# A change to a kernel

A Trainium2 kernel in raw Bass. Each change is traced through the code before it is run; then its result is given, and at the end why.

## The kernel

This version passes the check below. Parts that the changes do not touch are left out, as marked.

~~~python
from contextlib import ExitStack
import concourse.bass as bass
# ... lines 3 to 8 stand in the diff
P = 128
EPS = 1e-5
def xattn_moe(nc, x, ctx_t, w_qkv, w_o, b_qk, b_v, b_o, wg, bg, w1, b1, w2, b2, out):
    NB, S, D = x.shape
    KEYS = ctx_t.shape[1] // NB
    KPAD = KEYS + KEYS % 2
    H, DH = 16, 8
    G, J = 4, 4
    QUAD = 4
    QT, QK = QUAD * S, QUAD * KEYS
    NQ = NB // QUAD
    HH = H // 2
    E, R = b2.shape[1], wg.shape[1] // b2.shape[1]
    FC = b1.shape[1] // E
    T = NB * S // 2
    TG = T // P
    STEPS = E * FC
    RS = 2 * STEPS
    HALF = 512
# ... lines 28 to 33 stand in the diff
        def sem(name):
            return stack.enter_context(nc.semaphore(name))
        ident = sb("ident", [P, P])
        wqkv = sb("wqkv", [P, 3, D])
        wqkv_hi = sb("wqkv_hi", [P, 3, D], F32R)
        wqkv_lo = sb("wqkv_lo", [P, 3, D], F32R)
        wo = sb("wo", [P, D])
        bqk = sb("bqk", [P, 2])
        bv = sb("bv", [KEYS, D])
        bo = sb("bo", [P, D])
        head_mask = sb("head_mask", [P, J])
        wgs = sb("wgs", [P, R * E])
        bgs = sb("bgs", [P, R * E])
        w1_hi = sb("w1_hi", [P, STEPS * P], F32R)
        w1_lo = sb("w1_lo", [P, STEPS * P], F32R)
        w2_hi = sb("w2_hi", [P, STEPS * P], F32R)
# ... lines 50 to 115 stand in the diff
        s_y, s_stt, s_acc, s_chi, s_split = sem("s_y"), sem("s_stt"), sem("s_acc"), sem("s_chi"), sem("s_split")
        s_tanh2 = sem("s_tanh2")
        s_gl, s_gate, s_arg, s_tanh, s_cw = sem("s_gl"), sem("s_gate"), sem("s_arg"), sem("s_tanh"), sem("s_cw")
        s_cwp, s_cwt, s_row, s_cwb = sem("s_cwp"), sem("s_cwt"), sem("s_row"), sem("s_cwb")
        s_ftp, s_fin, s_out = sem("s_ftp"), sem("s_fin"), sem("s_out")
        logit = sb("logit", [P, TG, E])
        hi2 = sb("hi2", [P, TG, 2])
        lo2 = sb("lo2", [P, TG, 2])
# ... lines 124 to 130 left out
        tanh = sb("tanh", [P, TG, E])
        cw = sb("cw", [P, P])
        cw_t = sb("cw_t", [E * TG, P])
        ps_h = ps[:, 0:4].rearrange("p (s b) c -> p s (b c)", s=2)
        ps_y = ps[:, 4:6]
        block = stack.enter_context(nc.Block())
        def wait_apart(eng, semaphore, value):
            eng.wait_ge(semaphore, value)
# ... lines 139 to 145 stand in the diff
            sp.dma_start(w1s.rearrange("p (e f) -> p e f", e=E), w1.rearrange("e h f -> h e f")).then_inc(s_in_f, 16)
            for dst, src in ((wgs[:], wg), (bgs[:], bg[None, :].to_broadcast([P, R * E])), (b1s[:], b1), (b2s[:], b2)):
                sp.dma_start(dst, src).then_inc(s_in_f, 16)
            sp.dma_start(w2s.rearrange("p (c h) -> p c h", h=D), w2.rearrange("(c p) h -> p c h", p=P)).then_inc(s_in_w2, 16)
            def row(n):
                sp.wait_ge(s_cwt, n + 1)
                sp.dma_start(cw_row, cw_t[:]).then_inc(s_row, 16)
            row(0)
            with sp.Fori(0, R - 1) as r:
# ... lines 155 to 157 left out
            for t in range(2):
                for i in range(2):
                    n = 2 * t + i
                    sp.wait_ge(s_fin, n + 1)
                    sp.dma_start(out.rearrange("b s d -> s b d")[:, 4 * n:4 * n + 4],
                                 xb[:, 4 * n:4 * n + 4]).then_inc(s_out, 16)
            sp.wait_ge(s_out, 64)
        @block.gpsimd
        def _(pool):
            nc.gpsimd.memset(ident[:], 0.0).then_inc(s_pool, 1)
            nc.gpsimd.memset(later[:], 0.0).then_inc(s_pool, 1)
# ... lines 169 to 175 stand in the diff
            nc.gpsimd.memset(cw[:], 0.0).then_inc(s_pool, 1)
            for e in range(E):
# ... lines 178 to 195 stand in the diff
                    nc.gpsimd.tensor_tensor(k_slot[:, slot, part], k[:, one].bitcast(F32).to_broadcast([P, J, KPAD]),
                                            head_mask[:, :, None].to_broadcast([P, J, KPAD]), ALU.mult).then_inc(s_qk_slot, 1)
# ... lines 198 to 224 stand in the diff
            def spread(t, n):
                wait_apart(pool, s_row, 16 * (n + 1))
                nc.gpsimd.partition_broadcast(cw_all[:, t].rearrange("p e t -> p (e t)"), cw_row, P)\
                    .then_inc(s_cwb, 1)
            def accumulate(r, k):
                t, y = k // STEPS, 8 * r + k // FC
                pool.wait_ge(s_stt, 2 * y + 4)
                pool.wait_ge(s_acc, y + 2)
                nc.gpsimd.tensor_tensor(cur[:, t], cur[:, t], y_w[:, (k // FC) % 2], ALU.add).then_inc(s_acc, 1)
            def split(r, t):
                n = 2 * r + t
                wait_apart(pool, s_acc, 8 * r + 4 * t + 6)
                nc.gpsimd.tensor_copy(cur_hi[:, t], cur[:, t]).then_inc(s_chi, 1)
                pool.wait_ge(s_chi, n + 1)
                nc.gpsimd.tensor_tensor(cur_lo[:, t], cur[:, t], cur_hi[:, t].bitcast(F32), ALU.subtract)\
# ... lines 240 to 244 left out
                    if k == 31 and not last:
                        spread(0, 2 * r + 2)
                    accumulate(r, k)
                    if k % STEPS == STEPS - 1 and not last:
                        split(r, k // STEPS)
            spread(0, 0)
            with pool.Fori(0, R - 1) as r:
                round_(r, False)
# ... lines 253 to 276 stand in the diff
                    if not (last and n == 3):
# ... lines 278 to 292 stand in the diff
                    act.wait_ge(s_lo, m - 1)
                nc.scalar.activation(hid[:, c % 2], ps_h[:, c % 2], ACT.Gelu_apprx_tanh,
                                     bias=b1s[:, c:c + 1]).then_inc(s_gelu, 1)
                act.wait_ge(s_gelu, m + 1)
                nc.scalar.activation(hid_hi[:, c % RING], hid[:, c % 2], ACT.Copy).then_inc(s_hi, 1)
            def gate_tanh(n):
                act.wait_ge(s_arg, n + 1)
                nc.scalar.activation(tanh[:], arg[:], ACT.Tanh, scale=0.5).then_inc(s_tanh, 1)
# ... lines 301 to 306 left out
                    if k + LAG < RS or not last:
                        hidden(RS * r + k + LAG, (k + LAG) % STEPS)
            gate_tanh(0)
            for m in range(LAG):
                hidden(m, m)
            with act.Fori(0, R - 1) as r:
                round_(r, False)
# ... lines 314 to 363 stand in the diff
                nc.vector.tensor_reduce(top[:, half].rearrange("p (g j) -> p g j", j=J), score, AX_X, ALU.max).then_inc(s_top, 1)
                dve.wait_ge(s_top, u + 1)
                nc.vector.tensor_tensor(probs[:, half].rearrange("p (g j) k -> p g j k", j=J), score,
                                        top[:, half].rearrange("p (g j) -> p g j", j=J)[:, :, :, None].to_broadcast([P, 2, J, KEYS]),
# ... lines 368 to 403 stand in the diff
                ins.then_inc(s_gate, 1)
                dve.wait_ge(s_gate, GATE * n + i + 1)
            def gate_logits(n, r):
                dve.wait_ge(s_gl, n + 1)
                step(n, 0, nc.vector.tensor_tensor(
                    logit[:], ps[:, 6, 0:TG * E].rearrange("p (g e) -> p g e", e=E),
                    bgs[:, bass.ds(r * E, E)][:, None, :].to_broadcast([P, TG, E]), ALU.add))
# ... lines 411 to 417 left out
            def gate_args(n):
                step(n, 7, nc.vector.tensor_tensor(arg1[:], logit[:], v12[:, 0, :, None].to_broadcast([P, TG, E]), ALU.subtract))
                step(n, 8, nc.vector.tensor_tensor(arg[:], logit[:], v12[:, 3, :, None].to_broadcast([P, TG, E]), ALU.subtract))
                nc.vector.tensor_tensor(arg[:], arg[:], arg1[:], ALU.add).then_inc(s_arg, 1)
            def gate_beats(n):
                step(n, 9, nc.vector.tensor_tensor(
                    ge[:], logit[:, :, :, None].to_broadcast([P, TG, E, E]),
                    logit[:, :, None, :].to_broadcast([P, TG, E, E]), ALU.is_ge))
                step(n, 10, nc.vector.tensor_tensor(ge[:], ge[:], later[:], ALU.mult))
                step(n, 11, nc.vector.tensor_tensor(beat[:], ge[:], ge[:].rearrange("p g e j -> p g j e"), ALU.subtract))
            def gate_wins(n):
                step(n, 12, nc.vector.tensor_tensor(wins2[:], beat[:, :, :, 0:2], beat[:, :, :, 2:4], ALU.add))
                step(n, 13, nc.vector.tensor_tensor(wins[:], wins2[:, :, :, 0], wins2[:, :, :, 1], ALU.add))
                step(n, 14, nc.vector.tensor_tensor(wins[:], wins[:], wins_needed[:], ALU.is_ge))
            def gate_weights(n):
                dve.wait_ge(s_tanh, n + 1)
                nc.vector.tensor_scalar(tanh[:], tanh[:], 0.5, 0.5, ALU.mult, ALU.add).then_inc(s_tanh2, 1)
                dve.wait_ge(s_tanh2, n + 1)
                nc.vector.tensor_tensor(cw[:, 0:E * TG].rearrange("p (e g) -> p g e", e=E), tanh[:], wins[:],
                                        ALU.mult).then_inc(s_cw, 1)
            def gate_turned(n):
                dve.wait_ge(s_cwp, n + 1)
                nc.vector.tensor_copy(cw_t[:], ps[0:E * TG, 7, 0:P]).then_inc(s_cwt, 1)
            def hidden_low(m, c):
                dve.wait_ge(s_hi, m + 1)
                nc.vector.tensor_tensor(hid_lo[:, c % RING], hid[:, c % 2], hid_hi[:, c % RING].bitcast(F32),
                                        ALU.subtract).then_inc(s_lo, 1)
            def weigh(r, k):
# ... lines 446 to 449 left out
                for h in range(2):
                    nc.vector.scalar_tensor_tensor(
                        y_w[:, (k // FC) % 2, h * HALF:(h + 1) * HALF], ps_y[:, h], b2s[:, e:e + 1],
                        cw_all[:, t, e, h * HALF:(h + 1) * HALF], ALU.add, ALU.mult).then_inc(s_stt, 1)
            def finish(n):
                dve.wait_ge(s_ftp, n + 1)
                nc.vector.tensor_tensor(xb[:, 4 * n:4 * n + 4], ps[:, 6 + n % 2].rearrange("p (b d) -> p b d", d=D),
                                        x1[:, 4 * n:4 * n + 4], ALU.add).then_inc(s_fin, 1)
# ... lines 458 to 492 left out
            with dve.Fori(0, R - 1) as r:
                round_(r, False)
            round_(R - 1, True)
            finish(2)
            finish(3)
        @block.tensor
        def _(pe):
            def product(dst, w_hi, w_lo, a_hi, a_lo, start=True, stop=True):
                nc.tensor.matmul(dst, w_hi, a_lo, start=start, stop=False)
                nc.tensor.matmul(dst, w_lo, a_hi, start=False, stop=False)
# ... lines 503 to 522 stand in the diff
                if not (isinstance(u, int) and u < 2):
                    pe.wait_ge(s_sub, u - 1)
                for step, (qp, kp) in enumerate(((0, 1), (1, 0), (0, 0))):
                    for g in (2 * half, 2 * half + 1):
                        rows = slice(32 * g, 32 * g + 32)
                        last = nc.tensor.matmul(ps_score[:, g, 0:J * KPAD], q_slot[rows, slot, qp],
                                                k_slot[rows, slot, kp].rearrange("p j k -> p (j k)"),
                                                start=(step == 0), stop=(step == 2))
                last.then_inc(s_score, 1)
            def turn_probs(u, half):
                pe.wait_ge(s_exp, u + 1)
                if not (isinstance(u, int) and u < 1):
                    pe.wait_ge(s_pt, u)
                for i in range(HH):
                    last = nc.tensor.transpose(ps_pt[:, i], probs[:, half, i], ident[:])
                last.then_inc(s_ptp, 1)
            def values(u, b, half, slot):
                pe.wait_ge(s_pt, u + 1)
                if half == 0:
                    pe.wait_ge(s_v_slot, b + 1)
                    if not (isinstance(b, int) and b < 2):
# ... lines 544 to 559 stand in the diff
            pair(0, False)
            with pe.Fori(1, NB // 2 - 1) as p:
# ... lines 562 to 581 stand in the diff
                    last = nc.tensor.matmul(ps[:, 6, i * E:(i + 1) * E], cur[:, t, i * P:(i + 1) * P],
                                            wgs[:, bass.ds(r * E, E)], start=True, stop=True)
                last.then_inc(s_gl, 1)
            def turn_gate(n):
                pe.wait_ge(s_cw, n + 1)
                nc.tensor.transpose(ps[:, 7, 0:P], cw[:], ident[:]).then_inc(s_cwp, 1)
            def first(m, c, t, n, wait_slot=True):
# ... lines 589 to 592 left out
                w = slice(c * P, (c + 1) * P)
                for h in range(2):
                    cols = slice(h * HALF, (h + 1) * HALF)
                    last = product(ps_h[:, c % 2, cols], w1_hi[:, w], w1_lo[:, w], cur_hi[:, t, cols], cur_lo[:, t, cols])
                last.then_inc(s_w1, 1)
            def second(r, k):
                c, y = k % STEPS, 8 * r + k // FC
                pe.wait_ge(s_lo, RS * r + k + 1)
                w = slice(c * P, (c + 1) * P)
                for h in range(2):
                    if c % FC == 0:
                        pe.wait_ge(s_stt, 2 * y + h + 1)
                    cols = slice(h * HALF, (h + 1) * HALF)
                    last = product(ps_y[:, h], w2_hi[:, w], w2_lo[:, w], hid_hi[:, c % RING, cols],
                                   hid_lo[:, c % RING, cols], c % FC == 0, c % FC == FC - 1)
                if c % FC == FC - 1:
                    last.then_inc(s_y, 1)
            def turn_back(n):
                t = n // 2
                pe.wait_ge(s_acc, 8 * (R - 1) + 4 * t + 6)
                for i in range(4):
                    c = (n % 2) * 4 + i
                    last = nc.tensor.transpose(ps[:, 6 + n % 2, i * P:(i + 1) * P], cur[:, t, c * P:(c + 1) * P], ident[:])
                last.then_inc(s_ftp, 1)
            def round_(r, last):
                for k in range(RS):
# ... lines 619 to 631 left out
                    if a < RS:
                        first(RS * r + a, a % STEPS, a // STEPS, 2 * r + a // STEPS)
                    elif not last:
                        first(RS * r + a, a % STEPS, 0, 2 * r + 2)
            pe.wait_ge(s_fsplit, 2)
            gate(0, 0, 0)
            for m in range(LAG):
                first(m, m, 0, 0, wait_slot=(m >= 2))
            turn_gate(0)
            with pe.Fori(0, R - 1) as r:
# ... lines 642 to 645 left out
def kernel(x, ctx_1024, L0_xattn_wq, L0_xattn_bq, L0_xattn_wk, L0_xattn_bk, L0_xattn_wv, L0_xattn_bv, L0_xattn_wo,
# ... lines 647 to 652 left out
    D = x.shape[-1]
    ctx = np.asarray(ctx_1024)
    arrays = {
        "x": laid(x),
        "ctx_t": laid(ctx.reshape(-1, D).T),
        "w_qkv": laid(np.stack([np.asarray(w).T for w in (L0_xattn_wq, L0_xattn_wk, L0_xattn_wv)], axis=1)),
        "w_o": laid(np.asarray(L0_xattn_wo).T),
# ... lines 660 to 662 left out
        "wg": laid(np.asarray(L0_ffn_Wg).transpose(1, 0, 2).reshape(D, -1)),
        "bg": laid(np.asarray(L0_ffn_bg).reshape(-1)),
        "w1": laid(L0_ffn_W1),
        "b1": laid(np.asarray(L0_ffn_b1).reshape(-1, 128).T),
        "w2": laid(np.asarray(L0_ffn_W2).reshape(-1, D)),
        "b2": laid(np.asarray(L0_ffn_b2).T),
# ... lines 669 to 676 left out
~~~

## The check

Each version is built for the chip and then run in the instruction-level simulator with its race detector on. The run must end, and the outputs must be finite and agree with the reference within bounds. A version can fail by a data race, a semaphore race, a deadlock, NaN or inf, wrong values, a read of memory that it has not written, or a refusal by the build. The simulator fills memory that was never written with NaN and refuses most reads of bytes that still belong to an earlier tile.

## Change 1, to the kernel above

~~~diff
--- before.py
+++ after.py
@@ -3,6 +3,8 @@
 from concourse import mybir
 F32 = mybir.dt.float32
 F32R = mybir.dt.float32r
+BF16 = mybir.dt.bfloat16
+F16 = mybir.dt.float16
 ALU = mybir.AluOpType
 ACT = mybir.ActivationFunctionType
 AX_X = mybir.AxisListType.X
@@ -28,6 +30,8 @@
     LAG = 3
     RING = 4
     SCALE = float(DH) ** -0.5
+    PSCALE = 2.0 ** 14
+    POOL_CONSTANTS = 15
     with ExitStack() as stack:
         def sb(name, shape, dt=F32):
             return stack.enter_context(nc.sbuf_tensor(name, shape, dt))
@@ -50,66 +54,73 @@
         w2_lo = sb("w2_lo", [P, STEPS * P], F32R)
         b1s = sb("b1s", [P, STEPS])
         b2s = sb("b2s", [P, E])
-        minus_half = sb("minus_half", [P, QUAD])
+        minus_half = sb("minus_half", [P, NB])
         later = sb("later", [P, TG, E, E])
         wins_needed = sb("wins_needed", [P, TG, E])
         xb = sb("xb", [P, NB, D])
         ctx_all = sb("ctx_all", [P, NB * KEYS])
-        stats = sb("stats", [P, QUAD, 6])
-        mean_var = sb("mean_var", [P, QUAD, 2])
-        var_eps = sb("var_eps", [P, QUAD])
-        rstd = sb("rstd", [P, QUAD])
-        xn = sb("xn", [P, QUAD, D])
-        ctx_hi = sb("ctx_hi", [P, QK], F32R)
-        ctx_lo = sb("ctx_lo", [P, QK], F32R)
-        k_full = sb("k_full", [P, QK])
+        stats = sb("stats", [P, NB, 6])
+        mean_var = sb("mean_var", [P, NB, 2])
+        var_eps = sb("var_eps", [P, NB])
+        rstd = sb("rstd", [P, NB])
+        xn = sb("xn", [P, 2, QUAD, D])
+        attn_t = ctx_all[:, 0:2 * QT].rearrange("p (s c) -> p s c", s=2)
         q_slot = sb("q_slot", [P, 2, 2, S], F32R)
         k_slot = sb("k_slot", [P, 2, 2, J, KPAD], F32R)
-        v_slot = sb("v_slot", [KEYS, 2, H, DH + 1])
+        v_slot = sb("v_slot", [KEYS, 2, H * 3 * (DH + 1)], BF16)
         top = sb("top", [P, 2, HH])
+        summed = sb("summed", [P, H, DH + 1])
         sum_inv = sb("sum_inv", [P, H])
-        attn_t = sb("attn_t", [P, QT])
         x1 = sb("x1", [P, NB, D])
         cur = sb("cur", [P, 2, T])
-        cur_hi = sb("cur_hi", [P, 2, T], F32R)
-        cur_lo = sb("cur_lo", [P, 2, T], F32R)
-        hid = sb("hid", [P, 2, T])
         def parts_of(whole, *sizes):
             at = [sum(sizes[:i]) for i in range(len(sizes) + 1)]
             assert at[-1] <= whole.shape[1]
             return [whole[:, a:b] for a, b in zip(at, at[1:])]
         shared_r = sb("shared_r", [P, 2 * RING * T], F32R)
-        q_hi, q_lo, k_hi, k_lo, xt_hi, xt_lo = parts_of(shared_r, NB * S, NB * S, NB * KPAD, NB * KPAD, QT, QT)
+        q_hi, q_lo, k_hi, k_lo = parts_of(shared_r, NB * S, NB * S, NB * KPAD, NB * KPAD)
         q_hi, q_lo, k_hi, k_lo = (a.rearrange("p (b s) -> p b s", b=NB) for a in (q_hi, q_lo, k_hi, k_lo))
         hid_hi, hid_lo = (a.rearrange("p (s t) -> p s t", s=RING) for a in parts_of(shared_r, RING * T, RING * T))
         shared = sb("shared", [P, 2 * E * T])
-        v_one, probs, probs_t, attn, q_full = parts_of(shared, NB * H * (DH + 1), H * KEYS, 2 * HH * S, NB * D, QT)
-        v_one = v_one[0:KEYS].rearrange("p (b h d) -> p b h d", b=NB, h=H)
+        v_parts, probs, probs_t, v_full = parts_of(shared, NB * H * 3 * (DH + 1) // 2, H * KEYS, 2 * HH * S, 2 * QT)
+        v_parts = v_parts[0:KEYS].bitcast(BF16).rearrange("p (b h c d) -> p b h c d", b=NB, h=H, c=3)
         probs = probs.rearrange("p (s h k) -> p s h k", s=2, h=HH)
-        probs_t = probs_t[0:KEYS].rearrange("p (s h t) -> p s h t", s=2, h=HH)
-        attn = attn.rearrange("p (b d) -> p b d", b=NB)
+        probs_t = probs_t[0:KEYS].bitcast(F16).rearrange("p (s c h t) -> p s c h t", s=2, c=2, h=HH)
+        v_full = v_full[0:KEYS].rearrange("p (s c) -> p s c", s=2)
+        attn = cur[:].rearrange("p t (b d) -> p (t b) d", d=D)
         cw_all = shared[:].rearrange("p (t e c) -> p t e c", t=2, e=E)
         w12s = sb("w12s", [P, 2 * STEPS * P])
         w1s, w2s = parts_of(w12s, STEPS * P, STEPS * P)
         cw_row = w12s[0:1, 0:E * T]
+        hid_or = sb("hid_or", [P, 2 * T])
+        hid = hid_or[:].rearrange("p (s t) -> p s t", s=2)
+        q_full, k_full = parts_of(hid_or, 2 * QT, 2 * QK)
+        q_full, k_full = q_full.rearrange("p (s c) -> p s c", s=2), k_full.rearrange("p (s c) -> p s c", s=2)
+        curs_r = sb("curs_r", [P, 4 * T], F32R)
+        cur_hi, cur_lo = (a.rearrange("p (t c) -> p t c", t=2) for a in parts_of(curs_r, 2 * T, 2 * T))
+        xt_hi, xt_lo = (a.rearrange("p (s c) -> p s c", s=2) for a in parts_of(curs_r, 2 * QT, 2 * QT))
+        ctx_r = sb("ctx_r", [P, 2 * NB * KEYS], F32R)
+        ctx_hi, ctx_lo = parts_of(ctx_r, NB * KEYS, NB * KEYS)
         x_or_y = sb("x_or_y", [P, NB * D])
         x_all = x_or_y[:].rearrange("p (b d) -> p b d", b=NB)
         y_w = x_or_y[:].rearrange("p (s t) -> p s t", s=2)
         ps = stack.enter_context(nc.psum_tensor("ps", [P, 8, 512], F32))
         ps_score = ps[:, 0:4]
         ps_pt = ps[0:KEYS, 4:6].rearrange("p b (h s) -> p (b h) s", s=S)
-        ps_o = ps[:, 6:8, 0:H * (DH + 1)].rearrange("p b (h d) -> p b h d", d=DH + 1)
-        s_in_x, s_in_w, s_in_f, s_in_w2 = sem("s_in_x"), sem("s_in_w"), sem("s_in_f"), sem("s_in_w2")
+        ps_o = ps[:, 6:8, 0:H * 3 * (DH + 1)].rearrange("p b (h c d) -> p b h c d", c=3, d=DH + 1)
+        s_in_x = [sem(f"s_in_x{q}") for q in range(NQ)]
+        s_in_w, s_in_f, s_in_w2 = sem("s_in_w"), sem("s_in_f"), sem("s_in_w2")
         s_ident, s_pool, s_mask, s_wsplit, s_fsplit = sem("s_ident"), sem("s_pool"), sem("s_mask"), sem("s_wsplit"), sem("s_fsplit")
-        s_whi, s_unread = sem("s_whi"), sem("s_unread")
+        s_whi, s_unread, s_xb = sem("s_whi"), sem("s_unread"), sem("s_xb")
         s_stats, s_mv, s_ve, s_rstd, s_xn = sem("s_stats"), sem("s_mv"), sem("s_ve"), sem("s_rstd"), sem("s_xn")
         s_xtp, s_xth, s_xtl = sem("s_xtp"), sem("s_xth"), sem("s_xtl")
         s_qp, s_qf, s_ql = sem("s_qp"), sem("s_qf"), sem("s_ql")
         s_ctxh, s_ctx, s_kp, s_kf, s_kl = sem("s_ctxh"), sem("s_ctx"), sem("s_kp"), sem("s_kf"), sem("s_kl")
-        s_vp, s_v = sem("s_vp"), sem("s_v")
+        s_vp, s_vf, s_vsplit, s_v = sem("s_vp"), sem("s_vf"), sem("s_vsplit"), sem("s_v")
         s_qk_slot, s_v_slot = sem("s_qk_slot"), sem("s_v_slot")
         s_score, s_top, s_sub, s_exp = sem("s_score"), sem("s_top"), sem("s_sub"), sem("s_exp")
-        s_ptp, s_pt, s_pv, s_inv, s_attn = sem("s_ptp"), sem("s_pt"), sem("s_pv"), sem("s_inv"), sem("s_attn")
+        s_ptp, s_pth, s_pt, s_osum = sem("s_ptp"), sem("s_pth"), sem("s_pt"), sem("s_osum")
+        s_pv, s_inv, s_attn = sem("s_pv"), sem("s_inv"), sem("s_attn")
         s_atp, s_at, s_op, s_x1 = sem("s_atp"), sem("s_at"), sem("s_op"), sem("s_x1")
         s_ctp, s_ct, s_chi3, s_cur3 = sem("s_ctp"), sem("s_ct"), sem("s_chi3"), sem("s_cur3")
         s_w1, s_gelu, s_hi, s_lo = sem("s_w1"), sem("s_gelu"), sem("s_hi"), sem("s_lo")
@@ -139,7 +150,9 @@
             eng.sem_inc(s_unread, 1)
         @block.sync
         def _(sp):
-            sp.dma_start(x_all, x.rearrange("b s d -> s b d")).then_inc(s_in_x, 16)
+            for q in range(NQ):
+                quad = slice(q * QUAD, (q + 1) * QUAD)
+                sp.dma_start(x_all[:, quad], x.rearrange("b s d -> s b d")[:, quad]).then_inc(s_in_x[q], 16)
             for dst, src in ((wqkv[:], w_qkv), (ctx_all[:], ctx_t), (wo[:], w_o), (bqk[:], b_qk),
                              (bv[:], b_v[None, :].to_broadcast([KEYS, D])), (bo[:], b_o[None, :].to_broadcast([P, D]))):
                 sp.dma_start(dst, src).then_inc(s_in_w, 16)
@@ -169,7 +182,8 @@
             pool.wait_ge(s_pool, 2)
             nc.gpsimd.affine_select(out=ident[:], in_=ident[:], compare_op=ALU.not_equal, fill=1.0, base=0,
                                     pattern=[[-1, P]], channel_multiplier=1).then_inc(s_ident, 1)
-            nc.gpsimd.memset(v_one, 1.0).then_inc(s_pool, 1)
+            nc.gpsimd.memset(v_parts[:, :, :, 0, DH], 1.0).then_inc(s_pool, 1)
+            nc.gpsimd.memset(v_parts[:, :, :, 1:3, DH], 0.0).then_inc(s_pool, 1)
             nc.gpsimd.memset(k_hi.bitcast(F32), 0.0).then_inc(s_pool, 1)
             nc.gpsimd.memset(k_lo.bitcast(F32), 0.0).then_inc(s_pool, 1)
             nc.gpsimd.memset(minus_half[:], -0.5).then_inc(s_pool, 1)
@@ -178,18 +192,29 @@
                 nc.gpsimd.memset(wins_needed[:, :, e], 2.0 - e).then_inc(s_pool, 1)
                 if e < E - 1:
                     nc.gpsimd.memset(later[:, :, e, e + 1:E], 1.0).then_inc(s_pool, 1)
-            def inverse_deviation(n):
-                wait_apart(pool, s_mv, n + 1)
-                nc.gpsimd.tensor_scalar(var_eps[:], mean_var[:, :, 1], EPS, 1.0, ALU.add, ALU.mult).then_inc(s_ve, 1)
+            def inverse_deviation(n, q):
+                quad = slice(q * QUAD, (q + 1) * QUAD)
+                pool.wait_ge(s_mv, n + 1)
+                nc.gpsimd.tensor_scalar(var_eps[:, quad], mean_var[:, quad, 1], EPS, 1.0, ALU.add, ALU.mult).then_inc(s_ve, 1)
                 pool.wait_ge(s_ve, n + 1)
-                nc.gpsimd.tensor_tensor(rstd[:], var_eps[:], minus_half[:], ALU.pow).then_inc(s_rstd, 1)
+                nc.gpsimd.tensor_tensor(rstd[:, quad], var_eps[:, quad], minus_half[:, quad], ALU.pow).then_inc(s_rstd, 1)
             pool.wait_ge(s_in_w, 96)
-            with pool.Fori(0, NQ) as q:
-                inverse_deviation(q)
-                nc.gpsimd.tensor_copy(ctx_hi[:], ctx_all[:, bass.ds(q * QK, QK)]).then_inc(s_ctxh, 1)
-                wait_apart(pool, s_ctxh, q + 1)
-                nc.gpsimd.tensor_tensor(ctx_lo[:], ctx_all[:, bass.ds(q * QK, QK)], ctx_hi[:].bitcast(F32),
-                                        ALU.subtract).then_inc(s_ctx, 1)
+            nc.gpsimd.tensor_copy(ctx_hi, ctx_all[:]).then_inc(s_ctxh, 1)
+            inverse_deviation(0, 0)
+            pool.wait_ge(s_ctxh, 1)
+            nc.gpsimd.tensor_tensor(ctx_lo, ctx_all[:], ctx_hi.bitcast(F32), ALU.subtract).then_inc(s_ctx, 1)
+            for q in range(1, NQ):
+                inverse_deviation(q, q)
+            for q in range(NQ):
+                pool.wait_ge(s_vf, q + 1)
+                full = v_full[:, q % 2].rearrange("p (b h d) -> p b h d", b=QUAD, h=H)
+                parts = [v_parts[:, q * QUAD:(q + 1) * QUAD, :, c, 0:DH] for c in range(3)]
+                for c in range(2):
+                    nc.gpsimd.tensor_copy(parts[c], full).then_inc(s_vsplit, 1)
+                    pool.wait_ge(s_vsplit, 4 * q + 2 * c + 1)
+                    nc.gpsimd.tensor_tensor(full, full, parts[c], ALU.subtract).then_inc(s_vsplit, 1)
+                    pool.wait_ge(s_vsplit, 4 * q + 2 * c + 2)
+                nc.gpsimd.tensor_copy(parts[2], full).then_inc(s_v, 1)
             def slots(b, slot):
                 one = bass.ds(b, 1)
                 for part, k in ((0, k_hi), (1, k_lo)):
@@ -198,27 +223,22 @@
                 for part, q in ((0, q_hi), (1, q_lo)):
                     nc.gpsimd.tensor_copy(q_slot[:, slot, part], q[:, one].bitcast(F32).rearrange("p b s -> p (b s)"))\
                         .then_inc(s_qk_slot, 1)
-                nc.gpsimd.tensor_copy(v_slot[:, slot], v_one[:, one].rearrange("p b h d -> p (b h) d")).then_inc(s_v_slot, 1)
+                nc.gpsimd.tensor_copy(v_slot[:, slot], v_parts[:, one].rearrange("p b h c d -> p (b h c d)")).then_inc(s_v_slot, 1)
             pool.wait_ge(s_mask, 1)
             pool.wait_ge(s_ql, NQ)
             pool.wait_ge(s_kl, NQ)
-            pool.wait_ge(s_v, NQ)
             slots(0, 0)
             slots(1, 1)
+            nc.gpsimd.tensor_tensor(xb[:], x_all, bo[:, None, :].to_broadcast([P, NB, D]), ALU.add).then_inc(s_xb, 1)
+            pool.wait_ge(s_whi, 2)
+            nc.gpsimd.tensor_tensor(w1_lo[:], w1s, w1_hi[:].bitcast(F32), ALU.subtract).then_inc(s_fsplit, 1)
+            nc.gpsimd.tensor_tensor(w2_lo[:], w2s, w2_hi[:].bitcast(F32), ALU.subtract).then_inc(s_fsplit, 1)
             with pool.Fori(1, NB // 2) as p:
                 for i in range(2):
                     wait_apart(pool, s_pv, 4 * p + 2 * i - 2)
                     slots(2 * p + i, i)
-            nc.gpsimd.tensor_tensor(xb[:], x_all, bo[:, None, :].to_broadcast([P, NB, D]), ALU.add).then_inc(s_pool, 1)
-            pool.wait_ge(s_in_f, 80)
-            nc.gpsimd.tensor_copy(w1_hi[:], w1s).then_inc(s_whi, 1)
-            pool.wait_ge(s_in_w2, 16)
-            nc.gpsimd.tensor_copy(w2_hi[:], w2s).then_inc(s_whi, 1)
-            pool.wait_ge(s_whi, 2)
-            nc.gpsimd.tensor_tensor(w1_lo[:], w1s, w1_hi[:].bitcast(F32), ALU.subtract).then_inc(s_fsplit, 1)
-            nc.gpsimd.tensor_tensor(w2_lo[:], w2s, w2_hi[:].bitcast(F32), ALU.subtract).then_inc(s_fsplit, 1)
-            with pool.Fori(0, NQ) as q:
-                inverse_deviation(q + NQ)
+            for q in range(NQ):
+                inverse_deviation(NQ + q, q)
             pool.wait_ge(s_cur3, NQ)
             pool.sem_inc(s_split, 2)
             pool.sem_inc(s_acc, 2)
@@ -253,24 +273,36 @@
             round_(R - 1, True)
         @block.scalar
         def _(act):
-            with act.Fori(0, NQ) as q:
-                act.wait_ge(s_xtp, q + 1)
-                nc.scalar.activation(xt_hi, ps[:, 6], ACT.Copy).then_inc(s_xth, 1)
-                act.wait_ge(s_qp, q + 1)
-                nc.scalar.activation(q_full, ps[:, 7], ACT.Identity, bias=bqk[:, 0:1])
-                nc.scalar.activation(q_hi[:, bass.ds(q * QUAD, QUAD)], ps[:, 7].rearrange("p (b s) -> p b s", s=S),
-                                     ACT.Identity, bias=bqk[:, 0:1]).then_inc(s_qf, 1)
-                act.wait_ge(s_kp, q + 1)
-                nc.scalar.activation(k_full[:], ps[:, 4, 0:QK], ACT.Identity, bias=bqk[:, 1:2])
-                nc.scalar.activation(k_hi[:, bass.ds(q * QUAD, QUAD), 0:KEYS],
-                                     ps[:, 4, 0:QK].rearrange("p (b s) -> p b s", s=KEYS),
-                                     ACT.Identity, bias=bqk[:, 1:2]).then_inc(s_kf, 1)
+            act.wait_ge(s_pool, POOL_CONSTANTS)
+            for i in range(NQ + 1):
+                if i < NQ:
+                    quad = slice(i * QUAD, (i + 1) * QUAD)
+                    act.wait_ge(s_kp, i + 1)
+                    if i >= 2:
+                        act.wait_ge(s_kl, i - 1)
+                    nc.scalar.activation(k_full[:, i % 2], ps[:, 2 + i % 2, 0:QK], ACT.Identity, bias=bqk[:, 1:2])
+                    nc.scalar.activation(k_hi[:, quad, 0:KEYS], ps[:, 2 + i % 2, 0:QK].rearrange("p (b s) -> p b s", s=KEYS),
+                                         ACT.Identity, bias=bqk[:, 1:2]).then_inc(s_kf, 1)
+                    act.wait_ge(s_xtp, i + 1)
+                    if i >= 2:
+                        act.wait_ge(s_qp, i - 1)
+                    nc.scalar.activation(xt_hi[:, i % 2], ps[:, i % 2], ACT.Copy).then_inc(s_xth, 1)
+                if i >= 1:
+                    q = i - 1
+                    act.wait_ge(s_qp, q + 1)
+                    if q >= 2:
+                        act.wait_ge(s_ql, q - 1)
+                    nc.scalar.activation(q_full[:, q % 2], ps[:, 6 + q % 2], ACT.Identity, bias=bqk[:, 0:1])
+                    nc.scalar.activation(q_hi[:, q * QUAD:i * QUAD], ps[:, 6 + q % 2].rearrange("p (b s) -> p b s", s=S),
+                                         ACT.Identity, bias=bqk[:, 0:1]).then_inc(s_qf, 1)
             def exp(u, half):
                 act.wait_ge(s_sub, u + 1)
                 nc.scalar.activation(probs[:, half], probs[:, half], ACT.Exp, scale=SCALE).then_inc(s_exp, 1)
             def keep_probs_t(u, half):
                 act.wait_ge(s_ptp, u + 1)
-                nc.scalar.activation(probs_t[:, half], ps_pt, ACT.Copy).then_inc(s_pt, 1)
+                if not (isinstance(u, int) and u < 2):
+                    act.wait_ge(s_pv, u - 1)
+                nc.scalar.activation(probs_t[:, half, 0], ps_pt, ACT.Copy, scale=PSCALE).then_inc(s_pth, 1)
             def pair(p, last):
                 for n in range(4):
                     u = 4 * p + n
@@ -278,15 +310,25 @@
                         exp(u + 1, (n + 1) % 2)
                     keep_probs_t(u, n % 2)
             exp(0, 0)
-            with act.Fori(0, NB // 2 - 1) as p:
+            act.wait_ge(s_in_f, 80)
+            nc.scalar.activation(w1_hi[:], w1s, ACT.Copy).then_inc(s_whi, 1)
+            act.wait_ge(s_in_w2, 16)
+            nc.scalar.activation(w2_hi[:], w2s, ACT.Copy).then_inc(s_whi, 1)
+            pair(0, False)
+            with act.Fori(1, NB // 2 - 1) as p:
                 pair(p, False)
             pair(NB // 2 - 1, True)
-            with act.Fori(0, NQ) as q:
-                act.wait_ge(s_atp, q + 1)
-                nc.scalar.activation(attn_t[:], ps[:, 6], ACT.Copy).then_inc(s_at, 1)
-                act.wait_ge(s_ctp, q + 1)
-                nc.scalar.activation(cur[:].rearrange("p t c -> p (t c)")[:, bass.ds(q * QT, QT)], ps[:, 5],
-                                     ACT.Copy).then_inc(s_ct, 1)
+            for i in range(NQ + 2):
+                if i < NQ:
+                    act.wait_ge(s_atp, i + 1)
+                    if i >= 2:
+                        act.wait_ge(s_op, i - 1)
+                    nc.scalar.activation(attn_t[:, i % 2], ps[:, i % 2], ACT.Copy).then_inc(s_at, 1)
+                if i >= 2:
+                    q = i - 2
+                    act.wait_ge(s_ctp, q + 1)
+                    nc.scalar.activation(cur[:].rearrange("p t c -> p (t c)")[:, q * QT:(q + 1) * QT], ps[:, 4 + q % 2],
+                                         ACT.Copy).then_inc(s_ct, 1)
             def hidden(m, c):
                 act.wait_ge(s_w1, m + 1)
                 if not (isinstance(m, int) and m < 2):
@@ -314,50 +356,55 @@
             round_(R - 1, True)
         @block.vector
         def _(dve):
+            dve.wait_ge(s_ident, 1)
+            nc.vector.tensor_reduce(head_mask[:], ident[:].rearrange("p (g j d) -> p j g d", g=G, j=J),
+                                    mybir.AxisListType.XY, ALU.add).then_inc(s_mask, 1)
             dve.wait_ge(s_in_w, 96)
             nc.vector.tensor_copy(wqkv_hi[:], wqkv[:]).then_inc(s_wsplit, 1)
             dve.wait_ge(s_wsplit, 1)
             nc.vector.tensor_tensor(wqkv_lo[:], wqkv[:], wqkv_hi[:].bitcast(F32), ALU.subtract).then_inc(s_wsplit, 1)
-            def moments(n, src):
-                for i in range(QUAD):
-                    last = nc.vector.bn_stats(stats[:, i], src(i))
+            def moments(n, q, src):
+                for i in range(q * QUAD, (q + 1) * QUAD):
+                    last = nc.vector.bn_stats(stats[:, i], src[:, i])
                 last.then_inc(s_stats, 1)
-                wait_apart(dve, s_stats, n + 1)
-                for i in range(QUAD):
+                dve.wait_ge(s_stats, n + 1)
+                for i in range(q * QUAD, (q + 1) * QUAD):
                     last = nc.vector.bn_aggr(mean_var[:, i], stats[:, i])
                 last.then_inc(s_mv, 1)
-            def normalise(n, src):
+            def normalise(n, q, src):
                 dve.wait_ge(s_rstd, n + 1)
                 for i in range(QUAD):
-                    last = nc.vector.tensor_scalar(xn[:, i], src(i), mean_var[:, i, 0:1], rstd[:, i:i + 1],
+                    b = q * QUAD + i
+                    last = nc.vector.tensor_scalar(xn[:, q % 2, i], src[:, b], mean_var[:, b, 0:1], rstd[:, b:b + 1],
                                                    ALU.subtract, ALU.mult)
                 last.then_inc(s_xn, 1)
-            dve.wait_ge(s_ident, 1)
-            nc.vector.tensor_reduce(head_mask[:], ident[:].rearrange("p (g j d) -> p j g d", g=G, j=J),
-                                    mybir.AxisListType.XY, ALU.add).then_inc(s_mask, 1)
-            dve.wait_ge(s_in_x, 16)
-            dve.wait_ge(s_pool, 14)
-            with dve.Fori(0, NQ) as q:
-                def x_of(i):
-                    return x_all[:, bass.ds(q * QUAD + i, 1)].rearrange("p b d -> p (b d)")
-                moments(q, x_of)
-                normalise(q, x_of)
-                dve.wait_ge(s_xth, q + 1)
-                nc.vector.tensor_tensor(xt_lo, ps[:, 6], xt_hi.bitcast(F32), ALU.subtract).then_inc(s_xtl, 1)
-                dve.wait_ge(s_qf, q + 1)
-                nc.vector.tensor_tensor(q_lo[:, bass.ds(q * QUAD, QUAD)], q_full.rearrange("p (b s) -> p b s", s=S),
-                                        q_hi[:, bass.ds(q * QUAD, QUAD)].bitcast(F32), ALU.subtract).then_inc(s_ql, 1)
-                dve.wait_ge(s_kf, q + 1)
-                nc.vector.tensor_tensor(k_lo[:, bass.ds(q * QUAD, QUAD), 0:KEYS],
-                                        k_full[:].rearrange("p (b s) -> p b s", s=KEYS),
-                                        k_hi[:, bass.ds(q * QUAD, QUAD), 0:KEYS].bitcast(F32), ALU.subtract).then_inc(s_kl, 1)
-                dve.wait_ge(s_vp, q + 1)
-                for i in range(QUAD):
-                    last = nc.vector.tensor_tensor(
-                        v_one[:, bass.ds(q * QUAD + i, 1), :, 0:DH].rearrange("p b h d -> p (b h) d"),
-                        ps[0:KEYS, 5, i * D:(i + 1) * D].rearrange("p (h d) -> p h d", d=DH),
-                        bv[:].rearrange("p (h d) -> p h d", d=DH), ALU.add)
-                last.then_inc(s_v, 1)
+            for i in range(NQ + 2):
+                if i < NQ:
+                    dve.wait_ge(s_in_x[i], 16)
+                    moments(i, i, x_all)
+                if 1 <= i <= NQ:
+                    q = i - 1
+                    if q >= 2:
+                        dve.wait_ge(s_xtp, q - 1)
+                    normalise(q, q, x_all)
+                    dve.wait_ge(s_xth, q + 1)
+                    nc.vector.tensor_tensor(xt_lo[:, q % 2], ps[:, q % 2], xt_hi[:, q % 2].bitcast(F32),
+                                            ALU.subtract).then_inc(s_xtl, 1)
+                if i >= 2:
+                    q = i - 2
+                    quad = slice(q * QUAD, (q + 1) * QUAD)
+                    dve.wait_ge(s_kf, q + 1)
+                    nc.vector.tensor_tensor(k_lo[:, quad, 0:KEYS], k_full[:, q % 2].rearrange("p (b s) -> p b s", s=KEYS),
+                                            k_hi[:, quad, 0:KEYS].bitcast(F32), ALU.subtract).then_inc(s_kl, 1)
+                    dve.wait_ge(s_vp, q + 1)
+                    if q >= 2:
+                        dve.wait_ge(s_v, q - 1)
+                    nc.vector.tensor_tensor(v_full[:, q % 2].rearrange("p (b d) -> p b d", d=D),
+                                            ps[0:KEYS, 4 + q % 2].rearrange("p (b d) -> p b d", d=D),
+                                            bv[:, None, :].to_broadcast([KEYS, QUAD, D]), ALU.add).then_inc(s_vf, 1)
+                    dve.wait_ge(s_qf, q + 1)
+                    nc.vector.tensor_tensor(q_lo[:, quad], q_full[:, q % 2].rearrange("p (b s) -> p b s", s=S),
+                                            q_hi[:, quad].bitcast(F32), ALU.subtract).then_inc(s_ql, 1)
             def softmax_shift(u, half):
                 score = ps_score[:, 2 * half:2 * half + 2, 0:G * KPAD].rearrange("p g (j k) -> p g j k", k=KPAD)[:, :, :, 0:KEYS]
                 dve.wait_ge(s_score, u + 1)
@@ -368,36 +415,51 @@
                                         ALU.subtract).then_inc(s_sub, 1)
             def scale_values(b, slot):
                 dve.wait_ge(s_pv, 2 * b + 2)
-                nc.vector.reciprocal(sum_inv[:], ps_o[:, slot, :, DH]).then_inc(s_inv, 1)
+                nc.vector.tensor_reduce(summed[:], ps_o[:, slot].rearrange("p h c d -> p h d c"), AX_X, ALU.add).then_inc(s_osum, 1)
+                dve.wait_ge(s_osum, b + 1)
+                nc.vector.reciprocal(sum_inv[:], summed[:, :, DH]).then_inc(s_inv, 1)
                 dve.wait_ge(s_inv, b + 1)
                 at = attn[:, b] if isinstance(b, int) else attn[:, bass.ds(b, 1)].rearrange("p b d -> p (b d)")
-                nc.vector.tensor_tensor(at.rearrange("p (h d) -> p h d", d=DH), ps_o[:, slot, :, 0:DH],
+                nc.vector.tensor_tensor(at.rearrange("p (h d) -> p h d", d=DH), summed[:, :, 0:DH],
                                         sum_inv[:, :, None].to_broadcast([P, H, DH]), ALU.mult).then_inc(s_attn, 1)
+            def low_part(u, half):
+                dve.wait_ge(s_pth, u + 1)
+                nc.vector.scalar_tensor_tensor(probs_t[:, half, 1], ps_pt, PSCALE, probs_t[:, half, 0], ALU.mult,
+                                               ALU.subtract).then_inc(s_pt, 1)
             def pair(p, first):
                 for n in range(4):
-                    softmax_shift(4 * p + n, n % 2)
-                    if n % 2 == 0 and not (first and n == 0):
+                    if not (first and n == 0):
+                        softmax_shift(4 * p + n, n % 2)
+                        low_part(4 * p + n - 1, (n + 1) % 2)
+                    if n % 2 == 1 and not (first and n == 1):
                         scale_values(2 * p - 1 + n // 2, (n // 2 + 1) % 2)
+            softmax_shift(0, 0)
             pair(0, True)
             with dve.Fori(1, NB // 2) as p:
                 pair(p, False)
+            low_part(2 * NB - 1, 1)
             scale_values(NB - 1, 1)
-            dve.wait_ge(s_pool, 15)
-            with dve.Fori(0, NQ) as q:
-                def x1_of(i):
-                    return x1[:, bass.ds(q * QUAD + i, 1)].rearrange("p b d -> p (b d)")
-                dve.wait_ge(s_op, q + 1)
-                nc.vector.tensor_tensor(x1[:, bass.ds(q * QUAD, QUAD)], ps[:, 7].rearrange("p (b d) -> p b d", d=D),
-                                        xb[:, bass.ds(q * QUAD, QUAD)], ALU.add).then_inc(s_x1, 1)
-                wait_apart(dve, s_x1, q + 1)
-                moments(NQ + q, x1_of)
-                normalise(NQ + q, x1_of)
-                dve.wait_ge(s_ct, q + 1)
-                nc.vector.tensor_copy(cur_hi[:].rearrange("p t c -> p (t c)")[:, bass.ds(q * QT, QT)], ps[:, 5]).then_inc(s_chi3, 1)
-                dve.wait_ge(s_chi3, q + 1)
-                nc.vector.tensor_tensor(cur_lo[:].rearrange("p t c -> p (t c)")[:, bass.ds(q * QT, QT)], ps[:, 5],
-                                        cur_hi[:].rearrange("p t c -> p (t c)")[:, bass.ds(q * QT, QT)].bitcast(F32),
-                                        ALU.subtract).then_inc(s_cur3, 1)
+            dve.wait_ge(s_xb, 1)
+            cur_hi_all, cur_lo_all = (a.rearrange("p t c -> p (t c)") for a in (cur_hi, cur_lo))
+            for i in range(NQ + 1):
+                if i < NQ:
+                    quad = slice(i * QUAD, (i + 1) * QUAD)
+                    dve.wait_ge(s_op, i + 1)
+                    nc.vector.tensor_tensor(x1[:, quad], ps[:, 2 + i % 2].rearrange("p (b d) -> p b d", d=D),
+                                            xb[:, quad], ALU.add).then_inc(s_x1, 1)
+                    dve.wait_ge(s_x1, i + 1)
+                    moments(NQ + i, i, x1)
+                if i >= 1:
+                    q = i - 1
+                    cols = slice(q * QT, (q + 1) * QT)
+                    if q >= 2:
+                        dve.wait_ge(s_ctp, q - 1)
+                    normalise(NQ + q, q, x1)
+                    dve.wait_ge(s_ct, q + 1)
+                    nc.vector.tensor_copy(cur_hi_all[:, cols], ps[:, 4 + q % 2]).then_inc(s_chi3, 1)
+                    dve.wait_ge(s_chi3, q + 1)
+                    nc.vector.tensor_tensor(cur_lo_all[:, cols], ps[:, 4 + q % 2], cur_hi_all[:, cols].bitcast(F32),
+                                            ALU.subtract).then_inc(s_cur3, 1)
             dve.sem_inc(s_stt, 2)
             GATE = 15
             def step(n, i, ins):
@@ -503,20 +565,31 @@
                 return nc.tensor.matmul(dst, w_hi, a_hi, start=False, stop=stop)
             pe.wait_ge(s_ident, 1)
             pe.wait_ge(s_wsplit, 2)
-            with pe.Fori(0, NQ) as q:
-                pe.wait_ge(s_xn, q + 1)
-                for i in range(QUAD):
-                    last = nc.tensor.transpose(ps[:, 6, i * S:(i + 1) * S], xn[:, i], ident[:])
-                last.then_inc(s_xtp, 1)
-                pe.wait_ge(s_ctx, q + 1)
-                product(ps[:, 4, 0:QK], wqkv_hi[:, 1], wqkv_lo[:, 1], ctx_hi[:], ctx_lo[:]).then_inc(s_kp, 1)
-                for i in range(QUAD):
-                    keys = slice(i * KEYS, (i + 1) * KEYS)
-                    last = product(ps[0:KEYS, 5, i * D:(i + 1) * D], ctx_hi[:, keys], ctx_lo[:, keys],
-                                   wqkv_hi[:, 2], wqkv_lo[:, 2])
-                last.then_inc(s_vp, 1)
-                pe.wait_ge(s_xtl, q + 1)
-                product(ps[:, 7], wqkv_hi[:, 0], wqkv_lo[:, 0], xt_hi, xt_lo).then_inc(s_qp, 1)
+            pe.wait_ge(s_ctx, 1)
+            for i in range(NQ + 1):
+                if i < NQ:
+                    quad = slice(i * QK, (i + 1) * QK)
+                    if i >= 2:
+                        pe.wait_ge(s_kf, i - 1)
+                        pe.wait_ge(s_vf, i - 1)
+                        pe.wait_ge(s_xtl, i - 1)
+                    product(ps[:, 2 + i % 2, 0:QK], wqkv_hi[:, 1], wqkv_lo[:, 1], ctx_hi[:, quad], ctx_lo[:, quad])\
+                        .then_inc(s_kp, 1)
+                    for b in range(QUAD):
+                        keys = slice((i * QUAD + b) * KEYS, (i * QUAD + b + 1) * KEYS)
+                        last = product(ps[0:KEYS, 4 + i % 2, b * D:(b + 1) * D], ctx_hi[:, keys], ctx_lo[:, keys],
+                                       wqkv_hi[:, 2], wqkv_lo[:, 2])
+                    last.then_inc(s_vp, 1)
+                    pe.wait_ge(s_xn, i + 1)
+                    for b in range(QUAD):
+                        last = nc.tensor.transpose(ps[:, i % 2, b * S:(b + 1) * S], xn[:, i % 2, b], ident[:])
+                    last.then_inc(s_xtp, 1)
+                if i >= 1:
+                    q = i - 1
+                    if q >= 2:
+                        pe.wait_ge(s_qf, q - 1)
+                    pe.wait_ge(s_xtl, q + 1)
+                    product(ps[:, 6 + q % 2], wqkv_hi[:, 0], wqkv_lo[:, 0], xt_hi[:, q % 2], xt_lo[:, q % 2]).then_inc(s_qp, 1)
             def scores(u, b, half, slot):
                 if half == 0:
                     pe.wait_ge(s_qk_slot, 4 * b + 4)
@@ -544,16 +617,19 @@
                         pe.wait_ge(s_attn, b - 1)
                 for i in range(HH):
                     h = half * HH + i
-                    last = nc.tensor.matmul(ps_o[:, slot, h], probs_t[:, half, i], v_slot[:, slot, h], start=True, stop=True)
+                    for part in range(2):
+                        last = nc.tensor.matmul(ps_o[:, slot, h].rearrange("p c d -> p (c d)"), probs_t[:, half, part, i],
+                                                v_slot[:, slot, h * 3 * (DH + 1):(h + 1) * 3 * (DH + 1)],
+                                                start=(part == 0), stop=(part == 1))
                 last.then_inc(s_pv, 1)
             def pair(p, last):
                 for n in range(4):
                     u = 4 * p + n
+                    if not (last and n >= 2):
+                        scores(u + 2, 2 * p + n // 2 + 1, n % 2, (n // 2 + 1) % 2)
                     if not (last and n == 3):
                         turn_probs(u + 1, (n + 1) % 2)
                     values(u, 2 * p + n // 2, n % 2, n // 2)
-                    if not (last and n >= 2):
-                        scores(u + 2, 2 * p + n // 2 + 1, n % 2, (n // 2 + 1) % 2)
             scores(0, 0, 0, 0)
             scores(1, 0, 1, 0)
             turn_probs(0, 0)
@@ -562,20 +638,30 @@
                 pair(p, False)
             pair(NB // 2 - 1, True)
             pe.wait_ge(s_attn, NB)
-            for q in range(NQ):
-                for i in range(QUAD):
-                    last = nc.tensor.transpose(ps[:, 6, i * S:(i + 1) * S],
-                                               attn[:, q * QUAD + i], ident[:])
-                last.then_inc(s_atp, 1)
-                pe.wait_ge(s_at, q + 1)
-                for i in range(QUAD):
-                    last = nc.tensor.matmul(ps[:, 7, i * D:(i + 1) * D], attn_t[:, i * S:(i + 1) * S], wo[:],
-                                            start=True, stop=True)
-                last.then_inc(s_op, 1)
-                pe.wait_ge(s_xn, NQ + q + 1)
-                for i in range(QUAD):
-                    last = nc.tensor.transpose(ps[:, 5, i * S:(i + 1) * S], xn[:, i], ident[:])
-                last.then_inc(s_ctp, 1)
+            for i in range(NQ + 2):
+                if i < NQ:
+                    if i >= 2:
+                        pe.wait_ge(s_at, i - 1)
+                    for b in range(QUAD):
+                        last = nc.tensor.transpose(ps[:, i % 2, b * S:(b + 1) * S], attn[:, i * QUAD + b], ident[:])
+                    last.then_inc(s_atp, 1)
+                if 1 <= i <= NQ:
+                    q = i - 1
+                    pe.wait_ge(s_at, q + 1)
+                    if q >= 2:
+                        pe.wait_ge(s_x1, q - 1)
+                    for b in range(QUAD):
+                        last = nc.tensor.matmul(ps[:, 2 + q % 2, b * D:(b + 1) * D], attn_t[:, q % 2, b * S:(b + 1) * S],
+                                                wo[:], start=True, stop=True)
+                    last.then_inc(s_op, 1)
+                if i >= 2:
+                    q = i - 2
+                    pe.wait_ge(s_xn, NQ + q + 1)
+                    if q >= 2:
+                        pe.wait_ge(s_cur3, q - 1)
+                    for b in range(QUAD):
+                        last = nc.tensor.transpose(ps[:, 4 + q % 2, b * S:(b + 1) * S], xn[:, q % 2, b], ident[:])
+                    last.then_inc(s_ctp, 1)
             def gate(t, n, r):
                 pe.wait_ge(s_split, n + 1)
                 for i in range(TG):
~~~

### Trace

1. Hunks in order.
- Header: F16/BF16 names, PSCALE = 2^14, POOL_CONSTANTS = 15.
- Buffers: `xn`, `xt_*`, `q_full`, `k_full`, `v_full` double-buffered. `attn` lies in `cur`, `attn_t` in `ctx_all`, `xt` in `curs_r`, `q_full`/`k_full` in `hid_or`. `v_parts` is three bf16 parts, `probs_t` two fp16 parts, `ctx_r` holds all keys.
- SP: one semaphore per quad of x.
- Pool: constants, whole-context split, V split, earlier `xb` and `w*_lo`; `s_v` wait dropped before `slots`.
- ScalarE: pipelined prologue (banks 0-3, 6, 7), `w*_hi`, scaled probabilities, pipelined epilogue.
- VectorE: the same pipelines, `low_part`, `summed`.
- TensorE: the same pipelines, two-part values matmul, `scores` moved first in `pair`.

2. Sizes. `k == 31` as a round's end gives RS = 32, STEPS = 16; T = 1024 with HALF = 512; S = D = 128 follows, so NB = 16, NQ = 4, QT = 512, TG = 8, E = FC = 4. KEYS is not printed. The old `shared` assert, 6912 + 16·KEYS <= 8192, bounds it at 80. The new sum is 3456 + 2048 + 1024 + 16·KEYS <= 7808, under 8192. `hid_or`: 1024 + 8·KEYS <= 1664 of 2048. `shared_r`: 4096 + 32·KPAD <= 6656 of 8192. `attn_t` needs 16·KEYS >= 1024, so KEYS >= 64; the input is not shown to settle that.

3. SBUF total, bytes per partition.
- Weights, constants and biases through `wins_needed`: 40360. `xb` 8192, statistics 640, `xn` 4096, `q_slot` 2048, `v_slot`/`top`/`summed`/`sum_inv` 2432, `x1` and `cur` 16384, `shared_r` and `shared` 65536, `w12s` 16384, `hid_or` 8192, `curs_r` 16384, `x_or_y` 8192. Sum 188840.
- Gate buffers: the seven left-out lines match seven used names (`v12`, `arg`, `arg1`, `ge`, `beat`, `wins2`, `wins`), about 1792; with the printed ones 3200. Sum 192040.
- KEYS-dependent: 64 + 64 + 128 = 256 bytes per key, at 80 keys 20480. Total 212520 against about 208 KiB. Tight, but it fits for every KEYS the old assert allowed, apart from small padding.

4. Does `s_pool` reach 15? ident, later, two `v_parts` memsets, `k_hi`, `k_lo`, `minus_half`, `cw` make 8; wins_needed 4 and later 3 make 15. All precede Pool's `s_in_w` wait, so ScalarE's `act.wait_ge(s_pool, POOL_CONSTANTS)` is met. VectorE's `k_lo` write follows `s_kf`, hence the memset.

5. Prologue, progress. TensorE i=0: K0, V0, then waits `s_xn` 1. VectorE: moments 0, moments 1, normalise 0 (Pool's `s_rstd` 1), then `s_xth` 1, which ScalarE gives after `s_kp` 1 and `s_xtp` 1. TensorE i=1: K1, V1, transpose 1 after xn 2 (VectorE i=2), then Q0. VectorE i=2 ends with k_lo 0, v 0, q_lo 0; `s_qf` 1 comes from ScalarE i=1. Pool needs `s_mv` 4 before any V split: VectorE reaches moments 3 at i=3 and first waits `s_v` at i=4 (q=2, value 1). TensorE i=3 waits kf, vf, xtl 2, all given by VectorE i=3 or earlier. The final trips close likewise.

6. Prologue, reuse. Bank i%2 waits `s_xtl` i-1; 2+i%2 `s_kf`; 4+i%2 `s_vf`; 6+q%2 `s_qf`. `xt_hi` waits `s_qp`, `xn` `s_xtp`, `q_full` `s_ql`, `k_full` `s_kl`, `v_full` `s_v` q-1 (quad q-2 finished). Each reader of a bank is behind the previous one by `s_xth` for banks 0 and 1. No open slot.

7. Is `slots` allowed to read `v_parts` with the `s_v` wait removed? The Trainium skill's GPSIMD page warns that consecutive Pool instructions are no barrier between cores. `slots(0,0)` and `slots(1,1)` read quad 0 only; `s_ql` 4 implies VectorE passed q=3's `s_v` >= 2, so quad 0 is complete. Later batches first wait `s_pv` >= 2, behind `s_v_slot` 1 from an instruction after quad 3's last copy on Pool, which also copies over the same partitions core by core. Constant columns are behind `s_pool` through ScalarE. Closed.

8. Pool's split: each subtract and each next copy waits the exact `s_vsplit` count (4q+1 ... 4q+4). `w*_lo` wait `s_whi` 2, which ScalarE raises after `exp(0)`; that needs only `slots(0,0)`, already issued. No cycle.

9. Attention. TensorE: scores 0, 1, turn 0, then scores 2, turn 1, values 0, scores 3, turn 2, values 1, scores 4. VectorE: shift 0, shift 1, low 0, shift 2, low 1, shift 3, low 2, scale 0, shift 4, low 3, shift 5, low 4, scale 1. ScalarE: exp 0, exp 1, keep 0, exp 2, keep 1. Turn 1 needs `s_pt` 1 = low 0, after keep 0, after exp 1, after shift 1: available. Scores 4 needs `slots(2,0)` after `s_pv` 2 = values 1, which precedes it. Scale 1 needs values 3, which needs turn 4 first, needing low 3 and exp 4: both earlier. Values 4 needs `s_attn` 1 = scale 0. Last trip: scores 31 at n=1, turn 31 at n=2, then `low_part(31)` and `scale_values(15)`. No cycle.

10. Does moving `scores` first let shift(u) overwrite `probs` still read by turn(u-2)? Order is turn(u-2), values(u-3), scores(u). The TensorE page states that matmuls complete in program order, so `s_score` u+1 covers turn(u-2). `probs_t[half, 0]` waits `s_pv` u-1; part 1 follows `s_pth`; `ps_pt` is rewritten only after `s_pt` u. Closed.

11. Values: 16·27 = 432 columns fit one bank. Part 0 starts and part 1 follows at once on the same columns, so the PSUM page's bank-wide bit clear by a later head touches only finished groups. Operands are 16-bit SBUF, 2-byte aligned. Mixing fp16 with bf16 is not ruled on by the Trainium skill; this leaves a small build risk. 16384 fits fp16; the factor cancels in the division, since the ones column sums to the same scale.

12. Epilogue. ScalarE overwrites `cur` quad q after `s_ctp` q+1, which follows the transposes of attn quads up to q+2, so the alias is read first. `attn_t` waits `s_op`, bank 0/1 `s_at`, 2/3 `s_x1`, 4/5 `s_cur3`, `xn` `s_ctp`. Walk: op 1, op 2, normalise 0 after moments 1, ctp 1 at TensorE i=2, ct 1 at ScalarE i=2; VectorE i=2 then needs op 3 from TensorE i=3, before that trip's xn 6. Progresses to the end. `x_all` is reused as `y_w` only after `s_xb`.

13. Nothing found fails on every schedule, or on a possible one. The riskiest new access is the `v_parts` read in `slots`, closed by `dve.wait_ge(s_v, q - 1)` through `s_ql`, and by `s_pv`. Remaining doubts are the tight SBUF total and the mixed 16-bit matmul. A pass is forecast.

Verdict before the run: it passes the check (chance of passing: 79 in 100).

### Result

The version passed the check.

## Why change 1 passed

A near version deadlocked:

~~~text
DeadlockException: Deadlock detected!
simulate(): machine quiescent with 60 timeline(s) still parked — deadlock:
  core 0 I-1105: parked on SemWait { wait: SyncWait { sync_type: semaphore, id: 137, ant_name: Some("s_score"), wait_mode: sem_ge_imm, wait_value: Some(1), wait_reg: None }, receive_overhead_ns: 7 }
  core 0 I-181: parked on SemWait { wait: SyncWait { sync_type: semaphore, id: 109, ant_name: Some("s_mask"), wait_mode: sem_ge_imm, wait_value: Some(1), wait_reg: None }, receive_overhead_ns: 8 }
[cut]
~~~

From that version to this one:

~~~diff
--- before.py
+++ after.py
@@ -357,4 +357,7 @@
         @block.vector
         def _(dve):
+            dve.wait_ge(s_ident, 1)
+            nc.vector.tensor_reduce(head_mask[:], ident[:].rearrange("p (g j d) -> p j g d", g=G, j=J),
+                                    mybir.AxisListType.XY, ALU.add).then_inc(s_mask, 1)
             dve.wait_ge(s_in_w, 96)
             nc.vector.tensor_copy(wqkv_hi[:], wqkv[:]).then_inc(s_wsplit, 1)
~~~

The break shown is at the increment behind Pool's `pool.wait_ge(s_mask, 1)`. The change deletes the old `head_mask` reduction, which stood after the `normalise` helper, and puts it at the top of the VectorE block: `nc.vector.tensor_reduce(head_mask[:], ...).then_inc(s_mask, 1)`. In the printed lines this is the only increment of `s_mask` and the only write of `head_mask`.

The near version lacks exactly those lines. Its message shows a wait for `s_mask` >= 1 parked, and one for `s_score` >= 1. The code links them: Pool stops before `slots(0, 0)`, so `s_qk_slot` stays 0. TensorE's `scores(0, 0, 0, 0)` waits `s_qk_slot` 4, so `s_score` never reaches 1, which `softmax_shift(0, 0)` needs. The message names the two semaphores; the chain comes from the code, and the other parked waits are cut off.

The rule is from code and message: a `wait_ge` on a semaphore that nothing increments parks for ever. Here the moved reduction waits only `s_ident`, which Pool raises before any wait on VectorE, so the order closes. `slots` reads `head_mask` after the same wait, so the write is ordered too.

The trace in hindsight. The forecast was right, but no step decided this point. Step 1's VectorE line, "the same pipelines, `low_part`, `summed`", omits the moved `head_mask` reduction; no step follows `s_mask` from its increment to Pool's wait. Step 8 calls `slots(0,0)` "already issued", and step 9 builds on it, without that check.

Step 7's "`slots(0,0)` and `slots(1,1)` read quad 0 only" holds: batches 0 and 1 lie in quad 0, and `s_ql` 4 follows VectorE's wait for `s_v` 2. Step 4's count recounts to 8 + 4 + 3 = 15.

Step 5 is wrong in one detail: it says that VectorE gives "kf, vf, xtl 2", but `s_kf` is raised by ScalarE, whose trip i=1 brings it to 2, so its conclusion stands. Step 3's gate buffers rest on left-out lines, and step 2's KEYS on an input shape that is not shown. The pass settles both doubts, the SBUF total and the fp16 with bf16 matmul, for the check only; the chip was not run.

To carry over. When a change moves a block that carries a semaphore increment, find where its one increment now stands, and check that it is issued once and that its own waits come before the waiter needs it.
